# A change to a kernel

A Trainium2 kernel in raw Bass. Each change is traced through the code before it is run; then its result is given, and at the end why.

## The inputs

From the reference program:

~~~python
kernel_name = 'mk_rec_standalone_d1_rec_r8_6c65bb'
~~~

The reference program's inputs, by name, type and shape:

~~~text
r_dense_x: float32 [512, 13]
r_cat_idx: int32 [512, 26]
L0_rec_emb_table: float32 [26, 12500, 128]
L0_rec_Wd1: float32 [13, 512]
L0_rec_bd1: float32 [512]
L0_rec_Wd2: float32 [512, 256]
L0_rec_bd2: float32 [256]
L0_rec_Wdf: float32 [256, 128]
L0_rec_bdf: float32 [128]
L0_rec_Wt1: float32 [479, 1024]
L0_rec_bt1: float32 [1024]
L0_rec_Wt2: float32 [1024, 1024]
L0_rec_bt2: float32 [1024]
L0_rec_Wt3: float32 [1024, 512]
L0_rec_bt3: float32 [512]
L0_rec_Wt4: float32 [512, 256]
L0_rec_bt4: float32 [256]
L0_rec_Wo: float32 [256, 1]
L0_rec_bo: float32 [1]
~~~

## The kernel

This version passes the check below.

~~~python
import concourse.bass as bass
from concourse import mybir
from contextlib import ExitStack
F32 = mybir.dt.float32
F32R = mybir.dt.float32r
I32 = mybir.dt.int32
U32 = mybir.dt.uint32
ALU = mybir.AluOpType
ACT = mybir.ActivationFunctionType
P = 128
N_CAT, N_CONT, E, VOCAB = 26, 13, 128, 12500
BATCH = 512
TILES = BATCH // P
BOT = [N_CONT, 512, 256, E]
NZ = N_CAT + 1
HALF = NZ // 2
PAIRS = NZ * HALF
PAIR_CHUNKS = 3
IC = NZ // PAIR_CHUNKS
PC = IC * HALF
TOP = [PAIRS + E, 1024, 1024, 512, 256]
M1, M2, M3 = (n // P for n in TOP[1:4])
HALF2 = TOP[2] // 2
Q = 4
GROUPS = P // Q
HALF_G = GROUPS // 2
GATHERS = TILES * N_CAT
BLOCK = 13
ZG = 4
Z_BANKS = [(n, min(ZG, N_CAT - n)) for n in range(0, N_CAT, ZG)]
NB = len(Z_BANKS)
SAMPLES = [(n + k) * P // N_CAT for n, k in Z_BANKS]
READY = [0] + [m // Q for m in SAMPLES]
RING = 40
PRODUCTS_2, PRODUCTS_3 = 6 * M1, 3 * M2
AT_2, AT_3 = M1, M1 + PRODUCTS_2
STEPS = {
    6: [("t", 1, 1)], AT_2 + 4: [("g", 0, 1)], AT_2 + 10: [("t", 2, 2)], AT_2 + 27: [("t", 3, 3)],
    AT_2 + 36: [("g", 2, 3)], AT_2 + 40: [("t", 4, 4)], AT_3 + 1: [("t", 5, 5)], AT_3 + 7: [("t", 6, 6)],
    AT_3 + 11: [("g", 4, 6)], AT_3 + 22: [("p", 0, 0)],
}
FIRST_STEP = (2, 0, 0)
TURN_3, LAYER_4 = 0, 3
TURN_2 = (PRODUCTS_2 // 2 + 6, 6)
SPLIT_3 = (10, 20, 34, 44)
SPLITS = M1 + M2 // 2
COLS = {}
_at = 0
for _name, _n in (("bd1", 4), ("bd2", 2), ("bdf", 1), ("bt1", M1), ("bt4", 2), ("Wo", 2), ("bo", 1)):
    COLS[_name] = _at
    _at += _n
N_SMALL = _at
ROW2, ROW3, ROW4, ROWO = 0, TOP[2], TOP[2] + TOP[3], TOP[2] + TOP[3] + TOP[4]
N_ROWS = ROWO + TOP[4]
def at_least(engine, sem, n):
    if n > 0:
        engine.wait_ge(sem, n)
def build(nc, x_t, cat_idx, emb, small, rows_in, wd1, wd2, wdf, wt1, wt2, wt3, wt4, out):
    ctx = ExitStack()
    with ctx:
        def sb(name, shape, dt=F32, where=ctx):
            return where.enter_context(nc.sbuf_tensor(name, shape, dt))
        def pb(name, shape, dt=F32):
            return ctx.enter_context(nc.psum_tensor(name, shape, dt))
        def sem(name):
            return ctx.enter_context(nc.semaphore(name))
        w1 = sb("w1", [P, PAIR_CHUNKS, TOP[1]])
        w2h = sb("w2h", [P, M1, TOP[2]], F32R)
        w3h = sb("w3h", [P, M2, TOP[3]], F32R)
        with ExitStack() as whole:
            w2 = sb("w2", [P, M1, TOP[2]], where=whole)
            w3 = sb("w3", [P, M2, TOP[3]], where=whole)
        w2l = sb("w2l", [P, M1, TOP[2]], F32R)
        w3l = sb("w3l", [P, M2, TOP[3]], F32R)
        w4 = sb("w4", [P, M3, TOP[4]])
        sm = sb("sm", [P, N_SMALL])
        bc = sb("bc", [P, N_ROWS])
        rows = sb("rows", [P, RING, E])
        zt = sb("zt", [P, GROUPS, Q, 32])
        raw = sb("raw", [P, 2, HALF2])
        xt = sb("xt", [P, PAIR_CHUNKS, P])
        dense_t = sb("dense_t", [P, BATCH])
        pre = sb("pre", [P, TILES, M1, P])
        ident = sb("ident", [P, P])
        row_of = sb("row_of", [P, GATHERS], I32)
        act = sb("act", [P, 2, HALF2])
        a3 = sb("a3", [P, M3, P])
        z4 = sb("z4", [P, 2, TOP[4]])
        logits = sb("logits", [P, TILES - 1])
        probs = sb("probs", [TILES - 1, P])
        last_probs = sb("last_probs", [1, P])
        a4 = sb("a4", [P, 2, P])
        table_warm = sb("table_warm", [P, 1])
        with ExitStack() as start:
            xb = sb("xb", [P, NZ + HALF, 32], where=start)
            with ExitStack() as first:
                wdf_sb = sb("wdf_sb", [P, 2, BOT[3]], where=first)
                idx = sb("idx", [P, GATHERS], I32, where=first)
                idx_clip = sb("idx_clip", [P, GATHERS], I32, where=first)
                idx_neg = sb("idx_neg", [P, GATHERS], I32, where=first)
                place = sb("place", [P, BLOCK], I32, where=first)
                of_26 = sb("of_26", [P, 2, BLOCK], I32, where=first)
                base = sb("base", [P, 2, BLOCK], I32, where=first)
            xp = sb("xp", [P, NZ, HALF], where=start)
            sb("gap", [P, 2 * M1 * P - 32 * (NZ + HALF) - PAIRS], where=start)
            w1d = sb("w1d", [P, TOP[1]], where=start)
            wd2_sb = sb("wd2_sb", [P, 4, BOT[2]], where=start)
        a1h = sb("a1h", [P, M1, P], F32R)
        a1l = sb("a1l", [P, M1, P], F32R)
        a2h = sb("a2h", [P, M2, P], F32R)
        a2l = sb("a2l", [P, M2, P], F32R)
        xc = act[:, 0, :][0:N_CONT, :]
        wd1_sb = a3[:].rearrange("p a b -> p (a b)")[0:N_CONT, :]
        flat_pre = pre[:].rearrange("p t m b -> p (t m b)")
        h1 = flat_pre[:, 0:4 * BATCH].rearrange("p (m b) -> p m b", m=4)
        h2 = flat_pre[:, 4 * BATCH:6 * BATCH].rearrange("p (m b) -> p m b", m=2)
        tp = pb("tp", [P, 2, 512])
        ft = pb("ft", [P, 2, 512])
        gp = pb("gp", [P, 2, 512])
        mp = pb("mp", [P, 2, 512])
        idx_in = sem("idx_in")
        bottom_in = sem("bottom_in")
        small_in = sem("small_in")
        wd2_in = sem("wd2_in")
        w1d_in = sem("w1d_in")
        w1_in = [sem(f"w1_in{c}") for c in range(PAIR_CHUNKS)]
        w4_in = sem("w4_in")
        rows_sem = sem("rows_sem")
        w_in = [sem(f"w_in{n}") for n in range(SPLITS)]
        place_made = sem("place_made")
        base_step = sem("base_step")
        ident_made = sem("ident_made")
        zeroed = sem("zeroed")
        idx_step = sem("idx_step")
        gathered = [[sem(f"gathered{p}_{b}") for b in range(NB)] for p in range(2)]
        bot_ready = sem("bot_ready")
        bot_out = sem("bot_out")
        pre_ready = sem("pre_ready")
        pre_out = sem("pre_out")
        w_hi = sem("w_hi")
        w_lo = sem("w_lo")
        ft_ready = sem("ft_ready")
        zt_act = sem("zt_act")
        zt_dve = sem("zt_dve")
        zt_dense = sem("zt_dense")
        gram_ready = sem("gram_ready")
        xb_ready = sem("xb_ready")
        xp_act = sem("xp_act")
        xp_dve = sem("xp_dve")
        pairs_ready = sem("pairs_ready")
        xt_ready = sem("xt_ready")
        l1_ready = sem("l1_ready")
        l1_out = sem("l1_out")
        a1_hi = sem("a1_hi")
        a1_lo = sem("a1_lo")
        l2_ready = sem("l2_ready")
        a2_hi = sem("a2_hi")
        a2_lo = sem("a2_lo")
        l3_ready = sem("l3_ready")
        raw_ready = sem("raw_ready")
        turned = sem("turned")
        a3_ready = sem("a3_ready")
        l4_ready = sem("l4_ready")
        z4_ready = sem("z4_ready")
        logits_ready = sem("logits_ready")
        probs_ready = sem("probs_ready")
        row_ready = sem("row_ready")
        z4t_ready = sem("z4t_ready")
        a4_ready = sem("a4_ready")
        last_ready = sem("last_ready")
        last_probs_ready = sem("last_probs_ready")
        out_done = sem("out_done")
        def bias(name, m):
            return sm[:, COLS[name] + m:COLS[name] + m + 1]
        def sums(n):
            return gp[:, :, 0:HALF_G * NZ].rearrange("p r (k j) -> p j r k", k=HALF_G)[:, 0:n, :, :]
        def pairs_of(i0, n):
            flat = xb[:].rearrange("p a b -> p (a b)")
            return bass.AP(tensor=flat.tensor, offset=flat.offset + 33 * i0 + 32, ap=[list(flat.ap[0]), [33, n], [32, HALF]])
        def bank_pieces(n):
            b = n % NB
            at, end = Z_BANKS[b][0] * P, (Z_BANKS[b][0] + Z_BANKS[b][1]) * P
            first, last = -(-at // N_CAT), end // N_CAT
            samples = zt[:].rearrange("p g q f -> p (g q) f")
            bank = ft[:, n % 2, :]
            pieces = [(samples[:, first:last, 0:N_CAT], bank[:, first * N_CAT - at:last * N_CAT - at].rearrange("p (s f) -> p s f", f=N_CAT))]
            if at % N_CAT:
                pieces.append((samples[:, first - 1, at % N_CAT:N_CAT], bank[:, 0:N_CAT - at % N_CAT]))
            if end % N_CAT:
                pieces.append((samples[:, last, 0:end % N_CAT], bank[:, last * N_CAT - at:end - at]))
            return pieces
        def steps(t, place):
            if t == TILES - 1:
                return ()
            return [("t", 0, 0)] if place == FIRST_STEP[t] else STEPS.get(place, ())
        def pairs_bank():
            return mp[0:PC, 1, 0:PAIR_CHUNKS * P]
        def split_weights(n):
            if n < M1:
                return [w[:, n, :] for w in (w2, w2h, w2l)]
            k = 2 * (n - M1)
            return [w[:, k:k + 2, :].rearrange("p k n -> p (k n)") for w in (w3, w3h, w3l)]
        block = ctx.enter_context(nc.Block())
        @block.sync
        def _(sp):
            sp.dma_start(idx[:], cat_idx).then_inc(idx_in, 16)
            sp.dma_start(wd1_sb[:], wd1).then_inc(bottom_in, 16)
            sp.dma_start(xc[:], x_t).then_inc(bottom_in, 16)
            sp.dma_start(sm[:], small).then_inc(small_in, 16)
            sp.dma_start(wd2_sb[:], wd2.rearrange("(k p) n -> p k n", p=P)).then_inc(wd2_in, 16)
            sp.wait_ge(idx_step, 4)
            sp.dma_start(wdf_sb[:], wdf.rearrange("(k p) n -> p k n", p=P)).then_inc(wd2_in, 16)
            def load_to_split(n):
                dst = split_weights(n)[0]
                if n < M1:
                    src = wt2[n * P:(n + 1) * P, :]
                else:
                    k = 2 * (n - M1)
                    src = wt3[k * P:(k + 2) * P, :].rearrange("(k p) n -> p k n", p=P)
                    dst = dst.rearrange("p (k n) -> p k n", k=2)
                sp.dma_start(dst, src).then_inc(w_in[n], 16)
            load_to_split(0)
            sp.dma_start(w1d[:], wt1[PAIRS:PAIRS + E, :]).then_inc(w1d_in, 16)
            for n in range(1, M1):
                if n >= 3:
                    sp.wait_ge(w_in[n - 2], 16)
                load_to_split(n)
            for c in range(PAIR_CHUNKS):
                if c < 2:
                    sp.wait_ge(w_in[M1 - 2 + c], 16)
                else:
                    sp.wait_ge(w1_in[0], 16)
                sp.dma_start(w1[0:PC, c, :], wt1[c * PC:(c + 1) * PC, :]).then_inc(w1_in[c], 16)
            sp.wait_ge(gathered[0][NB - 1], 16 * Z_BANKS[NB - 1][1])
            sp.dma_start(bc[:], bass.AP(tensor=rows_in.tensor, offset=rows_in.offset, ap=[[0, P], [1, N_ROWS]])).then_inc(rows_sem, 16)
            for n in range(M1, SPLITS):
                if n >= M1 + 1:
                    at_least(sp, rows_sem if n == M1 + 1 else w_in[n - 2], 16)
                load_to_split(n)
            sp.dma_start(w4[:], wt4.rearrange("(k p) n -> p k n", p=P)).then_inc(w4_in, 16)
            in_rows = out.rearrange("(t p) o -> t (p o)", p=P)
            sp.wait_ge(probs_ready, 1)
            sp.dma_start(in_rows[0:TILES - 1, :], probs[:]).then_inc(out_done, 16)
            sp.wait_ge(last_probs_ready, 1)
            sp.dma_start(in_rows[TILES - 1:TILES, :], last_probs[:]).then_inc(out_done, 16)
            sp.wait_ge(out_done, 32)
        @block.gpsimd
        def _(pool):
            pool.iota(place[:], pattern=[[P, BLOCK]], base=0, channel_multiplier=1).then_inc(place_made, 1)
            pool.memset(ident[:], 0.0).then_inc(ident_made, 1)
            pool.wait_ge(ident_made, 1)
            pool.affine_select(out=ident[:], in_=ident[:], compare_op=ALU.not_equal, fill=1.0, base=0,
                               pattern=[[-1, P]], channel_multiplier=1).then_inc(ident_made, 1)
            pool.wait_ge(idx_step, 4)
            for n in range(GATHERS):
                t, f = divmod(n, N_CAT)
                if n >= RING:
                    before, was = divmod(n - RING, N_CAT)
                    pool.wait_ge(ft_ready, NB * before + was // ZG + 1)
                pool.indirect_dma_start(
                    out=rows[:, n % RING, :], out_offset=None, in_=emb.rearrange("c v e -> (c v) e"),
                    in_offset=bass.IndirectOffsetOnAxis(ap=row_of[:, n:n + 1].bitcast(U32), axis=0),
                ).then_inc(gathered[t % 2][f // ZG], 16)
        @block.tensor
        def _(pe):
            def bottom():
                pe.wait_ge(bottom_in, 32)
                n = 0
                for m in range(4):
                    at_least(pe, bot_out, n - 1)
                    pe.matmul(mp[:, n % 2, :], wd1_sb[:, m * P:(m + 1) * P], xc[:], start=True, stop=True).then_inc(bot_ready, 1)
                    n += 1
                pe.wait_ge(wd2_in, 32)
                for m in range(2):
                    at_least(pe, bot_out, n - 1)
                    for k in range(4):
                        if m == 0:
                            pe.wait_ge(bot_out, k + 1)
                        last = pe.matmul(mp[:, n % 2, :], wd2_sb[:, k, m * P:(m + 1) * P], h1[:, k, :], start=(k == 0), stop=(k == 3))
                    last.then_inc(bot_ready, 1)
                    n += 1
                for k in range(2):
                    pe.wait_ge(bot_out, 4 + k + 1)
                    last = pe.matmul(mp[:, n % 2, :], wdf_sb[:, k, :], h2[:, k, :], start=(k == 0), stop=(k == 1))
                last.then_inc(bot_ready, 1)
            def dense_products(m):
                if m == 0:
                    pe.wait_ge(bot_out, 7)
                elif m >= 2:
                    pe.wait_ge(pre_out, m - 1)
                pe.matmul(mp[:, (m + 1) % 2, :], w1d[:, m * P:(m + 1) * P], dense_t[:], start=True, stop=True).then_inc(pre_ready, 1)
            def transpose_bank(t, b):
                n = NB * t + b
                first, count = Z_BANKS[b]
                pe.wait_ge(gathered[t % 2][b], 16 * count * (t // 2 + 1))
                at_least(pe, zt_dve if n % 2 else zt_act, n // 2)
                for k in range(count):
                    last = pe.transpose(ft[:, n % 2, k * P:(k + 1) * P], rows[:, (N_CAT * t + first + k) % RING, :], ident[:])
                last.then_inc(ft_ready, 1)
            def grams(t, a, b):
                n = NB * t + b
                if a == 0:
                    pe.wait_ge(zt_dense, t + 1)
                    at_least(pe, xb_ready, 2 * t)
                pe.wait_ge(zt_dve if n % 2 else zt_act, n // 2 + 1)
                if b > 0:
                    pe.wait_ge(zt_act if n % 2 else zt_dve, (n - 1) // 2 + 1)
                for g in range(READY[a], READY[b + 1]):
                    r, k = divmod(g, HALF_G)
                    for q in range(Q):
                        last = pe.matmul(gp[32 * q:32 * (q + 1), r, NZ * k:NZ * (k + 1)], zt[:, g, q, :], zt[:, g, q, 0:NZ],
                                         start=True, stop=True)
                if b == NB - 1:
                    last.then_inc(gram_ready, 1)
            def next_tile(t, place):
                for step, a, b in steps(t, place):
                    if step == "t":
                        transpose_bank(t + 1, b)
                    elif step == "g":
                        grams(t + 1, a, b)
                    else:
                        transpose_pairs(t + 1)
            def transpose_pairs(t):
                for c in range(PAIR_CHUNKS):
                    if c == 0:
                        pe.wait_ge(xp_act, t + 1)
                    if c == 1:
                        pe.wait_ge(xp_dve, t + 1)
                    src = xp[:, IC * c:IC * (c + 1), :].rearrange("p i d -> p (i d)")
                    last = pe.transpose(pairs_bank()[:, c * P:(c + 1) * P], src, ident[:])
                last.then_inc(pairs_ready, 1)
            def layer_1(t):
                for m in range(M1):
                    next_tile(t, m)
                    if m == 0:
                        pe.wait_ge(xt_ready, t + 1)
                    for k in range(PAIR_CHUNKS):
                        last = pe.matmul(tp[:, m // 4, (m % 4) * P:(m % 4 + 1) * P], w1[0:PC, k, m * P:(m + 1) * P], xt[0:PC, k, :],
                                         start=(k == 0), stop=(k == PAIR_CHUNKS - 1))
                    if m % 4 == 3:
                        last.then_inc(l1_ready, 1)
                    if t > 0 and m == TURN_3:
                        turn(t - 1, 2)
                    if t > 0 and m == LAYER_4:
                        layer_4(t - 1)
            def turn(t, h):
                pe.wait_ge(raw_ready, 3 * t + h + 1)
                for c in range(4):
                    last = pe.transpose(tp[:, min(h, 1), c * P:(c + 1) * P], raw[:, h % 2, c * P:(c + 1) * P], ident[:])
                last.then_inc(turned, 1)
            def layer_2(t):
                if t == 0:
                    pe.wait_ge(w_lo, M1)
                for n in range(PRODUCTS_2):
                    next_tile(t, AT_2 + n)
                    if n == TURN_2[0]:
                        turn(t, 0)
                    if n == PRODUCTS_2 // 2:
                        at_least(pe, z4_ready, t)
                    h, k, part = n // (3 * M1), n % (3 * M1) // 3, n % 3
                    cols = slice(h * HALF2, (h + 1) * HALF2)
                    if h == 0 and k % 4 == 0 and part == 0:
                        pe.wait_ge(a1_hi, 2 * t + k // 4 + 1)
                    if h == 0 and k % 4 == 0 and part == 2:
                        pe.wait_ge(a1_lo, 2 * t + k // 4 + 1)
                    a, w = ((a1h, w2h), (a1h, w2l), (a1l, w2h))[part]
                    last = pe.matmul(mp[:, h, :], a[:, k, :], w[:, k, cols], start=(k == 0 and part == 0), stop=(k == M1 - 1 and part == 2))
                    if k == M1 - 1 and part == 2:
                        last.then_inc(l2_ready, 1)
            def layer_3(t):
                for n in range(PRODUCTS_3):
                    next_tile(t, AT_3 + n)
                    if n == TURN_2[1]:
                        turn(t, 1)
                    k, part = n // 3, n % 3
                    if t == 0 and k % 2 == 0 and part == 0:
                        pe.wait_ge(w_lo, M1 + k // 2 + 1)
                    if k % 4 == 0 and part == 0:
                        pe.wait_ge(a2_hi, 2 * t + k // 4 + 1)
                    if k % 4 == 0 and part == 2:
                        pe.wait_ge(a2_lo, 2 * t + k // 4 + 1)
                    a, w = ((a2h, w3h), (a2h, w3l), (a2l, w3h))[part]
                    last = pe.matmul(mp[:, 0, :], a[:, k, :], w[:, k, :], start=(n == 0), stop=(n == PRODUCTS_3 - 1))
                last.then_inc(l3_ready, 1)
            def last_layers():
                t = TILES - 1
                banks = (mp[:, 1, 0:P], ft[:, 0, 0:P])
                def turn_half(h):
                    pe.wait_ge(raw_ready, 3 * t + 2 + h + 1)
                    for c in range(2):
                        last = pe.transpose(tp[:, h, c * P:(c + 1) * P], raw[:, 0, (2 * h + c) * P:(2 * h + c + 1) * P], ident[:])
                    last.then_inc(turned, 1)
                def layer_4_half(h):
                    pe.wait_ge(a3_ready, t + h + 1)
                    for m in range(2):
                        for k in (2 * h, 2 * h + 1):
                            last = pe.matmul(banks[m], w4[:, k, m * P:(m + 1) * P], a3[:, k, :], start=(k == 0), stop=(k == M3 - 1))
                        if h == 1:
                            last.then_inc(z4t_ready, 1)
                for h in range(2):
                    cols = slice(2 * h * P, 2 * (h + 1) * P)
                    for n in range(PRODUCTS_3):
                        if h == 0 and n == TURN_2[1]:
                            turn(t, 1)
                        if h == 1 and n == 6:
                            pe.wait_ge(logits_ready, TILES - 1)
                            pe.transpose(gp[0:TILES - 1, 0, 0:P], logits[:], ident[:]).then_inc(row_ready, 1)
                            turn_half(0)
                        if h == 1 and n == 16:
                            layer_4_half(0)
                        k, part = n // 3, n % 3
                        if h == 0 and k % 4 == 0 and part == 0:
                            pe.wait_ge(a2_hi, 2 * t + k // 4 + 1)
                        if h == 0 and k % 4 == 0 and part == 2:
                            pe.wait_ge(a2_lo, 2 * t + k // 4 + 1)
                        a, w = ((a2h, w3h), (a2h, w3l), (a2l, w3h))[part]
                        last = pe.matmul(mp[:, 0, cols] if h == 0 else gp[:, 1, 0:2 * P], a[:, k, :], w[:, k, cols], start=(n == 0), stop=(n == PRODUCTS_3 - 1))
                    last.then_inc(l3_ready, 1)
                turn_half(1)
                layer_4_half(1)
                for m in range(2):
                    pe.wait_ge(a4_ready, m + 1)
                    last = pe.matmul(gp[0:1, 0, P:2 * P], sm[:, COLS["Wo"] + m:COLS["Wo"] + m + 1], a4[:, m, :], start=(m == 0), stop=(m == 1))
                last.then_inc(last_ready, 1)
            def layer_4(t):
                if t == 0:
                    pe.wait_ge(w4_in, 16)
                for k in range(M3):
                    if k == 0:
                        pe.wait_ge(a3_ready, t + 1)
                    last = pe.matmul(mp[:, 1, 0:TOP[4]], a3[:, k, :], w4[:, k, :], start=(k == 0), stop=(k == M3 - 1))
                last.then_inc(l4_ready, 1)
            def keep_busy(n):
                pe.wait_ge(w_hi, 1)
                for _ in range(n):
                    pe.matmul(tp[:, 0, :], w2h[:, 0, 0:P], w2h[:, 0, 0:HALF2], start=True, stop=True)
            bottom()
            pe.wait_ge(ident_made, 2)
            transpose_bank(0, 0)
            transpose_bank(0, 1)
            pe.wait_ge(w1d_in, 16)
            dense_products(0)
            dense_products(1)
            transpose_bank(0, 2)
            pe.wait_ge(zeroed, 1)
            grams(0, 0, 0)
            grams(0, 1, 1)
            dense_products(2)
            dense_products(3)
            transpose_bank(0, 3)
            grams(0, 2, 2)
            dense_products(4)
            dense_products(5)
            transpose_bank(0, 4)
            grams(0, 3, 3)
            dense_products(6)
            transpose_bank(0, 5)
            grams(0, 4, 4)
            dense_products(7)
            keep_busy(3)
            grams(0, 5, 5)
            transpose_bank(0, 6)
            grams(0, 6, 6)
            keep_busy(6)
            transpose_pairs(0)
            keep_busy(2)
            for c in range(PAIR_CHUNKS):
                pe.wait_ge(w1_in[c], 16)
            pe.wait_ge(pre_out, M1)
            for t in range(TILES - 1):
                layer_1(t)
                layer_2(t)
                layer_3(t)
            t = TILES - 1
            layer_1(t)
            layer_2(t)
            last_layers()
        @block.scalar
        def _(sc):
            def split_hi(n):
                weights, high, _ = split_weights(n)
                sc.wait_ge(w_in[n], 16)
                sc.copy(high, weights).then_inc(w_hi, 1)
            def bottom_out(n):
                name, m, dst = (("bd1", n, h1[:, n, :]) if n < 4 else ("bd2", n - 4, h2[:, n - 4, :]) if n < 6 else ("bdf", 0, dense_t[:]))
                sc.wait_ge(bot_ready, n + 1)
                sc.activation(dst, mp[:, n % 2, :], ACT.Relu, bias=bias(name, m)).then_inc(bot_out, 1)
            def dense_products_out(m):
                sc.wait_ge(pre_ready, m + 1)
                sc.activation(pre[:, :, m, :], mp[:, (m + 1) % 2, :].rearrange("p (t b) -> p t b", t=TILES), ACT.Identity,
                              bias=bias("bt1", m)).then_inc(pre_out, 1)
            def features(t, b):
                n = NB * t + b
                if n % 2 == 0:
                    sc.wait_ge(ft_ready, n + 1)
                    for dst, src in bank_pieces(n):
                        last = sc.copy(dst, src)
                    last.then_inc(zt_act, 1)
                if b == 0:
                    sc.wait_ge(ft_ready, n + 1)
                    if t == 0:
                        sc.wait_ge(bot_out, 7)
                    sc.copy(zt[:, :, :, N_CAT].rearrange("p g q -> p q g"),
                            dense_t[:, t * P:(t + 1) * P].rearrange("p (q g) -> p q g", q=Q)).then_inc(zt_dense, 1)
            def next_tile(t, place):
                for step, _, b in steps(t, place):
                    if step == "t":
                        features(t + 1, b)
            def pairs_out(t):
                sc.wait_ge(xb_ready, 2 * t + 1)
                sc.copy(xp[:, 0:NZ - HALF, :], pairs_of(0, NZ - HALF)).then_inc(xp_act, 1)
                sc.wait_ge(pairs_ready, t + 1)
                sc.copy(xt[0:PC, :, :].rearrange("p c b -> p (c b)"), pairs_bank()).then_inc(xt_ready, 1)
            def layer_1_hi(t, h):
                sc.wait_ge(l1_out, 2 * t + h + 1)
                sc.activation(a1h[:, 4 * h:4 * h + 4, :].rearrange("p m b -> p (m b)"), act[:, h, :], ACT.Relu).then_inc(a1_hi, 1)
            def layer_2_hi(t, h):
                sc.wait_ge(turned, 3 * t + h + 1)
                sc.activation(a2h[:, 4 * h:4 * h + 4, :].rearrange("p m b -> p (m b)"), tp[:, h, :], ACT.Relu).then_inc(a2_hi, 1)
            def relu_3(t):
                sc.wait_ge(turned, 3 * t + 3)
                sc.activation(a3[:].rearrange("p m b -> p (m b)"), tp[:, 1, :], ACT.Relu).then_inc(a3_ready, 1)
            sc.wait_ge(ident_made, 2)
            sc.activation(table_warm[:], ident[:, 0:1], ACT.Sigmoid)
            sc.wait_ge(small_in, 16)
            for n in range(4):
                bottom_out(n)
            split_hi(0)
            split_hi(1)
            bottom_out(4)
            split_hi(2)
            split_hi(3)
            bottom_out(5)
            split_hi(4)
            bottom_out(6)
            features(0, 0)
            dense_products_out(0)
            dense_products_out(1)
            features(0, 2)
            split_hi(5)
            dense_products_out(2)
            dense_products_out(3)
            split_hi(6)
            dense_products_out(4)
            dense_products_out(5)
            split_hi(7)
            features(0, 4)
            dense_products_out(6)
            dense_products_out(7)
            features(0, 6)
            pairs_out(0)
            for t in range(TILES):
                for m in range(M1):
                    next_tile(t, m)
                    if t > 0 and m == TURN_3:
                        relu_3(t - 1)
                    if m == M1 - 2:
                        layer_1_hi(t, 0)
                layer_1_hi(t, 1)
                for n in range(PRODUCTS_2):
                    next_tile(t, AT_2 + n)
                    if t == 0 and n in SPLIT_3:
                        split_hi(M1 + SPLIT_3.index(n))
                    if n == TURN_2[0]:
                        layer_2_hi(t, 0)
                for n in range(PRODUCTS_3):
                    next_tile(t, AT_3 + n)
                    if n == TURN_2[1]:
                        layer_2_hi(t, 1)
                if t < TILES - 1:
                    pairs_out(t + 1)
            t = TILES - 1
            for h in range(2):
                sc.wait_ge(turned, 3 * t + 2 + h + 1)
                sc.activation(a3[:, 2 * h:2 * h + 2, :].rearrange("p m b -> p (m b)"), tp[:, h, 0:2 * P], ACT.Relu).then_inc(a3_ready, 1)
                if h == 0:
                    sc.wait_ge(row_ready, 1)
                    sc.activation(probs[:], gp[0:TILES - 1, 0, 0:P], ACT.Sigmoid, bias=bias("bo", 0)[0:TILES - 1, :]).then_inc(probs_ready, 1)
            for m, z in enumerate((mp[:, 1, 0:P], ft[:, 0, 0:P])):
                sc.wait_ge(z4t_ready, m + 1)
                sc.activation(a4[:, m, :], z, ACT.Relu, bias=bias("bt4", m)).then_inc(a4_ready, 1)
            sc.wait_ge(last_ready, 1)
            sc.activation(last_probs[:], gp[0:1, 0, P:2 * P], ACT.Sigmoid, bias=bias("bo", 0)[0:1, :]).then_inc(last_probs_ready, 1)
        @block.vector
        def _(ve):
            ve.wait_ge(place_made, 1)
            ve.tensor_scalar(of_26[:, 0, :], place[:], 2521.0, None, ALU.mult).then_inc(base_step, 1)
            ve.wait_ge(base_step, 1)
            ve.tensor_scalar(of_26[:, 1, :], of_26[:, 0, :], 16, None, ALU.logical_shift_right).then_inc(base_step, 1)
            ve.wait_ge(base_step, 2)
            ve.scalar_tensor_tensor(out=base[:, 0, :], in0=of_26[:, 1, :], scalar=float(-N_CAT), in1=place[:], op0=ALU.mult,
                                    op1=ALU.add).then_inc(base_step, 1)
            ve.wait_ge(base_step, 3)
            ve.tensor_scalar(base[:, 1, :], base[:, 0, :], float(VOCAB), None, ALU.mult).then_inc(base_step, 1)
            ve.wait_ge(idx_in, 16)
            ve.tensor_scalar(idx_clip[:], idx[:], float(-VOCAB), float(VOCAB - 1), ALU.max, ALU.min).then_inc(idx_step, 1)
            ve.wait_ge(idx_step, 1)
            ve.tensor_scalar(idx_neg[:], idx_clip[:], 0.0, float(VOCAB), ALU.is_lt, ALU.mult).then_inc(idx_step, 1)
            ve.wait_ge(idx_step, 2)
            ve.tensor_tensor(idx[:], idx_clip[:], idx_neg[:], ALU.add).then_inc(idx_step, 1)
            ve.wait_ge(idx_step, 3)
            ve.wait_ge(base_step, 4)
            ve.tensor_tensor(row_of[:].rearrange("p (k c) -> p k c", c=BLOCK), idx[:].rearrange("p (k c) -> p k c", c=BLOCK),
                             base[:, 1:2, :].to_broadcast([P, GATHERS // BLOCK, BLOCK]), ALU.add).then_inc(idx_step, 1)
            ve.memset(zt[:, :, :, NZ:32], 0.0).then_inc(zeroed, 1)
            def split_lo(n):
                weights, high, low = split_weights(n)
                ve.wait_ge(w_hi, n + 1)
                ve.tensor_tensor(low, weights, high.bitcast(F32), ALU.subtract).then_inc(w_lo, 1)
            def features(t, b):
                n = NB * t + b
                if n % 2:
                    ve.wait_ge(ft_ready, n + 1)
                    for dst, src in bank_pieces(n):
                        last = ve.tensor_copy(dst, src)
                    last.then_inc(zt_dve, 1)
            def next_tile(t, place):
                for step, _, b in steps(t, place):
                    if step == "t":
                        features(t + 1, b)
            def turn_sums(t):
                ve.wait_ge(gram_ready, t + 1)
                for x, n in ((xb[:, 0:NZ, :], NZ), (xb[:, NZ:NZ + HALF, :], HALF)):
                    ve.transpose(x, sums(n)).then_inc(xb_ready, 1)
                ve.wait_ge(xb_ready, 2 * (t + 1))
                ve.tensor_copy(xp[:, NZ - HALF:NZ, :], pairs_of(NZ - HALF, HALF)).then_inc(xp_dve, 1)
            def layer_1_sum(t, h):
                ve.wait_ge(l1_ready, 2 * t + h + 1)
                ve.tensor_tensor(act[:, h, :], tp[:, h, :], pre[:, t, 4 * h:4 * h + 4, :].rearrange("p m b -> p (m b)"), ALU.add).then_inc(l1_out, 1)
            def layer_1_lo(t, h):
                ve.wait_ge(a1_hi, 2 * t + h + 1)
                ve.scalar_tensor_tensor(out=a1l[:, 4 * h:4 * h + 4, :].rearrange("p m b -> p (m b)"), in0=act[:, h, :], scalar=0.0,
                                        in1=a1h[:, 4 * h:4 * h + 4, :].rearrange("p m b -> p (m b)").bitcast(F32),
                                        op0=ALU.max, op1=ALU.subtract).then_inc(a1_lo, 1)
            def layer_2_sum(t, h):
                ve.wait_ge(l2_ready, 2 * t + h + 1)
                ve.tensor_tensor(raw[:, h, :], mp[:, h, :], bc[:, ROW2 + h * HALF2:ROW2 + (h + 1) * HALF2], ALU.add).then_inc(raw_ready, 1)
            def layer_2_lo(t, h):
                ve.wait_ge(a2_hi, 2 * t + h + 1)
                ve.scalar_tensor_tensor(out=a2l[:, 4 * h:4 * h + 4, :].rearrange("p m b -> p (m b)"), in0=tp[:, h, :], scalar=0.0,
                                        in1=a2h[:, 4 * h:4 * h + 4, :].rearrange("p m b -> p (m b)").bitcast(F32),
                                        op0=ALU.max, op1=ALU.subtract).then_inc(a2_lo, 1)
            def layer_3_sum(t):
                ve.wait_ge(l3_ready, t + 1)
                ve.tensor_tensor(raw[:, 0, :], mp[:, 0, :], bc[:, ROW3:ROW3 + TOP[3]], ALU.add).then_inc(raw_ready, 1)
            def last_layers(t):
                ve.wait_ge(l4_ready, t + 1)
                ve.tensor_tensor(z4[:, 0, :], mp[:, 1, 0:TOP[4]], bc[:, ROW4:ROW4 + TOP[4]], ALU.add).then_inc(z4_ready, 1)
                ve.wait_ge(z4_ready, t + 1)
                ve.scalar_tensor_tensor(out=z4[:, 1, :], in0=z4[:, 0, :], scalar=0.0, in1=bc[:, ROWO:ROWO + TOP[4]], op0=ALU.max,
                                        op1=ALU.mult, accum_out=logits[:, t:t + 1]).then_inc(logits_ready, 1)
            for n in range(5):
                split_lo(n)
            features(0, 1)
            split_lo(5)
            features(0, 3)
            split_lo(6)
            split_lo(7)
            features(0, 5)
            turn_sums(0)
            for t in range(TILES):
                for m in range(M1):
                    next_tile(t, m)
                    if m == M1 // 2 - 1:
                        layer_1_sum(t, 0)
                    if m == M1 - 2:
                        layer_1_lo(t, 0)
                layer_1_sum(t, 1)
                layer_1_lo(t, 1)
                if t == 0:
                    ve.wait_ge(rows_sem, 16)
                if t > 0:
                    last_layers(t - 1)
                for n in range(PRODUCTS_2):
                    if n == PRODUCTS_2 // 2:
                        layer_2_sum(t, 0)
                    next_tile(t, AT_2 + n)
                    if t == 0 and n - 2 in SPLIT_3:
                        split_lo(M1 + SPLIT_3.index(n - 2))
                    if n == TURN_2[0]:
                        layer_2_lo(t, 0)
                layer_2_sum(t, 1)
                for n in range(PRODUCTS_3):
                    next_tile(t, AT_3 + n)
                    if n == TURN_2[1]:
                        layer_2_lo(t, 1)
                if t < TILES - 1:
                    turn_sums(t + 1)
                    layer_3_sum(t)
            t = TILES - 1
            for h, z in enumerate((mp[:, 0, 0:2 * P], gp[:, 1, 0:2 * P])):
                ve.wait_ge(l3_ready, t + h + 1)
                ve.tensor_tensor(raw[:, 0, 2 * h * P:2 * (h + 1) * P], z, bc[:, ROW3 + 2 * h * P:ROW3 + 2 * (h + 1) * P],
                                 ALU.add).then_inc(raw_ready, 1)
def pair_rows():
    rows = []
    for i in range(NZ):
        for d in range(1, HALF + 1):
            lo, hi = sorted((i, (i + d) % NZ))
            rows.append(lo * (2 * NZ - lo - 1) // 2 + hi - lo - 1)
    return rows
def kernel(**inputs):
    import numpy as np
    import concourse.bacc as bacc
    from concourse.bass_utils import run_bass_kernel_spmd as run
    a = {k.replace("L0_rec_", ""): np.asarray(v) for k, v in inputs.items()}
    small = np.concatenate([np.broadcast_to(a[n], (P, 1)) if n == "bo" else a[n].reshape(-1, P).T for n in COLS], axis=1)
    order = pair_rows() + list(range(PAIRS, PAIRS + E))
    flat = a["r_cat_idx"].reshape(TILES, Q, GROUPS, N_CAT).transpose(0, 2, 1, 3).reshape(GATHERS, P)
    laid_out = {
        "x_t": a["r_dense_x"].T, "cat_idx": flat.T, "emb": a["emb_table"], "small": small,
        "rows": np.concatenate([a[n].reshape(1, -1) for n in ("bt2", "bt3", "bt4", "Wo")], axis=1), "wd1": a["Wd1"], "wd2": a["Wd2"], "wdf": a["Wdf"],
        "wt1": a["Wt1"][order], "wt2": a["Wt2"], "wt3": a["Wt3"], "wt4": a["Wt4"],
    }
    nc = bacc.Bacc("TRN2", target_bir_lowering=False, num_devices=1, dynamic_dma_scratch_size=8192)
    arrays, args = {}, []
    for name, x in laid_out.items():
        x = np.ascontiguousarray(x)
        arrays[f"in_{name}"] = x
        args.append(nc.dram_tensor(f"in_{name}", x.shape, mybir.dt.from_np(x.dtype), kind="ExternalInput").ap())
    args.append(nc.dram_tensor("out_0", (BATCH, 1), F32, kind="ExternalOutput").ap())
    build(nc, *args)
    r = run(nc, [arrays], core_ids=[0])
    return r.results[0]["out_0"]
~~~

## The check

Each version is built for the chip and then run in the instruction-level simulator with its race detector on. The run must end, and the outputs must be finite and agree with the reference within bounds. A version can fail by a data race, a semaphore race, a deadlock, NaN or inf, wrong values, a read of memory that it has not written, or a refusal by the build. The simulator fills memory that was never written with NaN and refuses most reads of bytes that still belong to an earlier tile.

## Change 1, to the kernel above

~~~diff
--- before.py
+++ after.py
@@ -44,6 +44,7 @@
 TURN_2 = (PRODUCTS_2 // 2 + 6, 6)
 SPLIT_3 = (10, 20, 34, 44)
 SPLITS = M1 + M2 // 2
+PIECE = TOP[2] // 4
 COLS = {}
 _at = 0
 for _name, _n in (("bd1", 4), ("bd2", 2), ("bdf", 1), ("bt1", M1), ("bt4", 2), ("Wo", 2), ("bo", 1)):
@@ -83,9 +84,8 @@
         pre = sb("pre", [P, TILES, M1, P])
         ident = sb("ident", [P, P])
         row_of = sb("row_of", [P, GATHERS], I32)
-        act = sb("act", [P, 2, HALF2])
         a3 = sb("a3", [P, M3, P])
-        z4 = sb("z4", [P, 2, TOP[4]])
+        z4 = sb("z4", [P, TOP[4]])
         logits = sb("logits", [P, TILES - 1])
         probs = sb("probs", [TILES - 1, P])
         last_probs = sb("last_probs", [1, P])
@@ -109,7 +109,7 @@
         a1l = sb("a1l", [P, M1, P], F32R)
         a2h = sb("a2h", [P, M2, P], F32R)
         a2l = sb("a2l", [P, M2, P], F32R)
-        xc = act[:, 0, :][0:N_CONT, :]
+        xc = raw[:, 0, :][0:N_CONT, :]
         wd1_sb = a3[:].rearrange("p a b -> p (a b)")[0:N_CONT, :]
         flat_pre = pre[:].rearrange("p t m b -> p (t m b)")
         h1 = flat_pre[:, 0:4 * BATCH].rearrange("p (m b) -> p m b", m=4)
@@ -356,7 +356,7 @@
                     if n == TURN_2[0]:
                         turn(t, 0)
                     if n == PRODUCTS_2 // 2:
-                        at_least(pe, z4_ready, t)
+                        at_least(pe, logits_ready, t)
                     h, k, part = n // (3 * M1), n % (3 * M1) // 3, n % 3
                     cols = slice(h * HALF2, (h + 1) * HALF2)
                     if h == 0 and k % 4 == 0 and part == 0:
@@ -513,7 +513,7 @@
                 sc.copy(xt[0:PC, :, :].rearrange("p c b -> p (c b)"), pairs_bank()).then_inc(xt_ready, 1)
             def layer_1_hi(t, h):
                 sc.wait_ge(l1_out, 2 * t + h + 1)
-                sc.activation(a1h[:, 4 * h:4 * h + 4, :].rearrange("p m b -> p (m b)"), act[:, h, :], ACT.Relu).then_inc(a1_hi, 1)
+                sc.activation(a1h[:, 4 * h:4 * h + 4, :].rearrange("p m b -> p (m b)"), tp[:, h, :], ACT.Relu).then_inc(a1_hi, 1)
             def layer_2_hi(t, h):
                 sc.wait_ge(turned, 3 * t + h + 1)
                 sc.activation(a2h[:, 4 * h:4 * h + 4, :].rearrange("p m b -> p (m b)"), tp[:, h, :], ACT.Relu).then_inc(a2_hi, 1)
@@ -606,7 +606,10 @@
             def split_lo(n):
                 weights, high, low = split_weights(n)
                 ve.wait_ge(w_hi, n + 1)
-                ve.tensor_tensor(low, weights, high.bitcast(F32), ALU.subtract).then_inc(w_lo, 1)
+                for c in range(0, TOP[2], PIECE):
+                    cols = slice(c, c + PIECE)
+                    last = ve.tensor_tensor(low[:, cols], weights[:, cols], high[:, cols].bitcast(F32), ALU.subtract)
+                last.then_inc(w_lo, 1)
             def features(t, b):
                 n = NB * t + b
                 if n % 2:
@@ -626,10 +629,10 @@
                 ve.tensor_copy(xp[:, NZ - HALF:NZ, :], pairs_of(NZ - HALF, HALF)).then_inc(xp_dve, 1)
             def layer_1_sum(t, h):
                 ve.wait_ge(l1_ready, 2 * t + h + 1)
-                ve.tensor_tensor(act[:, h, :], tp[:, h, :], pre[:, t, 4 * h:4 * h + 4, :].rearrange("p m b -> p (m b)"), ALU.add).then_inc(l1_out, 1)
+                ve.tensor_tensor(tp[:, h, :], tp[:, h, :], pre[:, t, 4 * h:4 * h + 4, :].rearrange("p m b -> p (m b)"), ALU.add).then_inc(l1_out, 1)
             def layer_1_lo(t, h):
                 ve.wait_ge(a1_hi, 2 * t + h + 1)
-                ve.scalar_tensor_tensor(out=a1l[:, 4 * h:4 * h + 4, :].rearrange("p m b -> p (m b)"), in0=act[:, h, :], scalar=0.0,
+                ve.scalar_tensor_tensor(out=a1l[:, 4 * h:4 * h + 4, :].rearrange("p m b -> p (m b)"), in0=tp[:, h, :], scalar=0.0,
                                         in1=a1h[:, 4 * h:4 * h + 4, :].rearrange("p m b -> p (m b)").bitcast(F32),
                                         op0=ALU.max, op1=ALU.subtract).then_inc(a1_lo, 1)
             def layer_2_sum(t, h):
@@ -645,9 +648,9 @@
                 ve.tensor_tensor(raw[:, 0, :], mp[:, 0, :], bc[:, ROW3:ROW3 + TOP[3]], ALU.add).then_inc(raw_ready, 1)
             def last_layers(t):
                 ve.wait_ge(l4_ready, t + 1)
-                ve.tensor_tensor(z4[:, 0, :], mp[:, 1, 0:TOP[4]], bc[:, ROW4:ROW4 + TOP[4]], ALU.add).then_inc(z4_ready, 1)
+                ve.tensor_tensor(mp[:, 1, 0:TOP[4]], mp[:, 1, 0:TOP[4]], bc[:, ROW4:ROW4 + TOP[4]], ALU.add).then_inc(z4_ready, 1)
                 ve.wait_ge(z4_ready, t + 1)
-                ve.scalar_tensor_tensor(out=z4[:, 1, :], in0=z4[:, 0, :], scalar=0.0, in1=bc[:, ROWO:ROWO + TOP[4]], op0=ALU.max,
+                ve.scalar_tensor_tensor(out=z4[:], in0=mp[:, 1, 0:TOP[4]], scalar=0.0, in1=bc[:, ROWO:ROWO + TOP[4]], op0=ALU.max,
                                         op1=ALU.mult, accum_out=logits[:, t:t + 1]).then_inc(logits_ready, 1)
             for n in range(5):
                 split_lo(n)
~~~

### Trace

1. The hunks in order.
 - `PIECE = TOP[2] // 4` is new: 256.
 - SBUF `act` (2·512·4 = 4096 B per partition) is gone; `z4` shrinks from [P,2,256] to [P,256], 1024 B less.
 - `xc` moves from `act[:, 0, :]` to `raw[:, 0, :]`, partitions 0–12.
 - PE in `layer_2` at n = 24 waits on `logits_ready` ≥ t instead of `z4_ready` ≥ t, guarding mp bank 1.
 - ACT `layer_1_hi` reads `tp[:, h, :]`.
 - DVE `split_lo` becomes four column pieces with one `w_lo` increment.
 - DVE `layer_1_sum` adds in place into `tp[:, h, :]`; `layer_1_lo` reads it there.
 - DVE `last_layers` adds in place into `mp[:, 1, 0:256]`, reads it back, and writes `z4[:]`.

2. `PIECE` and `split_lo`. For n < 8, `split_weights` gives [P,1024] slices of w2, w2h and w2l. For n = 8..11 it gives k = 0, 2, 4, 6 with two rows of 512 flattened, again 1024 columns. `range(0, 1024, 256)` gives 0, 256, 512, 768, so all columns are covered. `low` reuses the freed bytes of `weights`; can one piece destroy another's input? Each piece reads and writes the same columns elementwise, so the pieces are disjoint. Only the last increments `w_lo`; DVE is strict FIFO in the Trainium skill, and the final piece completes after the earlier ones. The count stays 12 in total, matching PE's `w_lo` ≥ 8 and ≥ 8 + k//2 + 1 (last 12). No piece reads another's result, so no wait is needed between them.

3. SBUF layout. Everything allocated after `act` moves down, by 4096 B and then a further 1024 B after `z4`. The overlay of `xb`/`xp`/`gap` on `a1h`/`a1l` depends only on relative sizes: xb 1280 floats, xp 351, gap 2048 − 1280 − 351 = 417, together 2048 = a1h + a1l. Both removed sizes are multiples of 1024 B, so the relative placement survives. Space shrinks. No other line names `act` after the edit: its users were `xc`, `layer_1_sum`, `layer_1_hi` and `layer_1_lo`, all changed.

4. `xc` in `raw`. SP writes it and `bottom_in` reaches 32 with wd1; PE waits 32 and reads it in four matmuls, m = 0..3. Could `raw` be overwritten too soon? Its first other writer is `layer_2_sum(0, 0)`, behind `l2_ready` ≥ 1, which PE raises long after the bottom matmuls, in program order. Later readers of `raw` (the turns) wait for `raw_ready`, and by then all 128 partitions and 512 columns of the half have been written. Closed.

5. `tp` in place, tile 0. Matmuls m = 0..3 fill bank 0 and raise `l1_ready` to 1. DVE waits 1 and adds pre into bank 0 while PE writes bank 1 (m = 4..7): each half is 512 fp32 = 2 KiB, a separate bank. `l1_out` becomes 1; ACT reads bank 0 and `a1_hi` becomes 1; DVE waits for that, then reads bank 0 in `layer_1_lo`. So DVE's own write-then-read passes through ACT's semaphore, and ACT and DVE never share bank 0 at once. Half 1 repeats this with values 2. While DVE runs `layer_1_lo(0,0)`, ACT waits on `l1_out` 2 for bank 1.

6. Who overwrites `tp` next, now that it must live longer? PE `turn(t, 0)` writes bank 0 at n = 30 (`PRODUCTS_2 // 2 + 6`). Before that, at h = 0, PE waits `a1_hi` 2t+1 and 2t+2 (n = 0 and 12), and `a1_lo` 2t+1 and 2t+2 (n = 2 and 14). At t = 1 these are 3 and 4, at t = 3 they are 7 and 8. Every reader of both banks is therefore finished by n = 14. `turn(t, 1)` on bank 1 comes later still.

7. The other side: does the longer use meet older accesses to `tp`? In `layer_1(t)`, t > 0, m = 0 writes bank 0; the earlier `layer_2_hi/lo` readers were closed by the `a2_hi`/`a2_lo` waits in layer 3. `turn(t-1, 2)` writes bank 1 after m = 0, `relu_3` reads it, and `layer_4(t-1)` at m = 3 waits `a3_ready` ≥ t before m = 4 writes bank 1. The DVE sum of bank 1 needs `l1_ready` = 2t+2, after m = 7. `keep_busy` writes bank 0 only before tile 0's layer 1, on the same engine, and m = 0..3 overwrite it, each beginning with `start=True`.

8. Accumulation bits: the Trainium skill states DVE writes do not touch them; no matmul accumulates on a DVE-written sum, since later groups begin with start=True and the turns are transposes. Operands are legal: fp32 DVE writes to PSUM, one PSUM tensor input in each of `tensor_tensor` (tp, pre) and `scalar_tensor_tensor` (tp, a1h). The output covers its input exactly.

9. `mp` bank 1 in `last_layers(t-1)`. For t = 1: PE `layer_4(0)` at m = 3 raises `l4_ready` to 1; DVE adds in place, `z4_ready` = 1, DVE waits 1, then reads mp and raises `logits_ready` to 1. Is the bank protected until the second read? PE's next write to it is `layer_2(1)` n = 24, h = 1, behind `logits_ready` ≥ 1. At t = 3 the value is 3, equal to three calls. The old `z4_ready` wait would have been too early; the moved wait matches the moved last read. Meanwhile h = 0 matmuls go to mp bank 0.

10. ACT against that bank: `pairs_out(t)` reads `pairs_bank()` and gives `xt_ready`, which PE awaits before m = 0, so before `layer_4`. The next `transpose_pairs` is at layer 3 product 22, behind n = 24. At t = 0, `at_least` with 0 skips, and no `last_layers` precedes it.

11. Deadlock on the new wait? DVE calls `last_layers(t-1)` after `layer_1_lo(t, 1)` and before its n loop. It needs `l4_ready` t and `a1_hi` 2t+2, both derived from layer 1 of PE, already past. PE blocked at n = 24 holds none of these. Steps at places AT_2+4, 10 and so on follow `last_layers` on DVE, as PE's n = 4 to 23 work needs DVE only for `a1_lo` and gram banks issued earlier.

12. `z4[:]` is [P,256], matching `mp[:, 1, 0:256]` and the `bc` slice; nobody reads it. `accum_out` still targets `logits[:, t:t+1]`; PE waits 3 before transposing the logits. Arithmetic is unchanged throughout.

13. Weighing: no fault was found. The riskiest access is DVE's second read of mp bank 1 against PE's second-half layer 2; `at_least(pe, logits_ready, t)` closes it. The longer life of `tp` is closed by the `a1_lo` waits at n = 2 and 14. The forecast is that the version passes.

Verdict before the run: it passes the check (chance of passing: 93 in 100).

### Result

The version passed the check.

## Why change 1 passed

A near version failed with a data race:

~~~text
PsumBankConflict: PSUM bank conflict (core 0): PE WRITE(mp) and the earlier DVE READ(mp) both use PSUM bank 7, partitions 0-31, and nothing orders them: the earlier instruction is DVE instruction #100 and engine PE is only synchronized with DVE instructions through #99.
[cut]
~~~

From that version to this one:

~~~diff
--- before.py
+++ after.py
@@ -357,5 +357,5 @@
                         turn(t, 0)
                     if n == PRODUCTS_2 // 2:
-                        at_least(pe, z4_ready, t)
+                        at_least(pe, logits_ready, t)
                     h, k, part = n // (3 * M1), n % (3 * M1) // 3, n % 3
                     cols = slice(h * HALF2, (h + 1) * HALF2)
~~~

The weakest place is PSUM bank 7, `mp[:, 1, ...]`. Before the change, `last_layers` read it once, in the add that raises `z4_ready`. It now adds in place and reads the bank again in the `scalar_tensor_tensor` that raises `logits_ready`. PE next writes the bank with second-half matmuls of `layer_2(t)`, from n = 24. `at_least(pe, logits_ready, t)` makes PE wait for that last read: at t = 1 for 1, at t = 3 for 3, the third call's increment.

The near version differs only in waiting on `z4_ready`. Its message says a PE write to `mp` in bank 7 is unordered against DVE read #100, with PE synchronized only through #99. With four two-bank tensors allocated, `mp` is banks 6 and 7. Most likely #99 is the add and #100 the second read; the message gives no source lines. The old kernel was safe with `z4_ready` because its second instruction read SBUF `z4`.

The deciding rule comes from the message and the code: a wait must cover the last access. The Trainium skill states that a TensorE write and a VectorE access to one bank and quadrant at once raise a collision error. The longer-lived `tp` banks are closed by the `a1_lo` waits at n = 2 and n = 14, before the write at n = 30.

The trace in hindsight. The forecast was right. Step 9 decided it: it followed the second read of `mp` bank 1 and said that "the old `z4_ready` wait would have been too early", which is what the near version's message shows. Recounting gives `logits_ready` 1 to 3 for t = 1 to 3, `a1_lo` waits at n = 2 and 14, the turn at n = 30, and 2048 floats for the overlay. Step 2 takes the completion order of the four pieces from the strict FIFO queue, an inference rather than a stated completion rule. The pass settles the doubts of steps 5 to 7 and 11 about `tp` and deadlock for the simulator only; a chip run is not run.

To carry over. When a result moves from SBUF into the PSUM bank it came from, find the last instruction that now reads that bank, and check that the next TensorE writer's wait covers that instruction and not only an earlier one.
